# A change to a kernel

A Trainium2 kernel in Tile for eight cores. Each change is traced through the code before it is run; then its result is given, and at the end why.

## The kernel

This version passes the check below. Lines that stand in the diff are not repeated here, as marked.

~~~python
import concourse.bass as bass
# ... lines 2 to 8 stand in the diff
ALU = mybir.AluOpType
AX = mybir.AxisListType
# ... lines 11 to 25 stand in the diff
        tc.tile_pool(name="ptr", bufs=2, space=PSUM) as ptr,
# ... lines 27 to 326 stand in the diff
~~~

## The check

Each version is built for the chip and then run in the instruction-level simulator with its race detector on. The run must end, and the outputs must be finite and agree with the reference within bounds. A version can fail by a data race, a semaphore race, a deadlock, NaN or inf, wrong values, a read of memory that it has not written, or a refusal by the build. The simulator fills memory that was never written with NaN and refuses most reads of bytes that still belong to an earlier tile. Tile gives a tile its slot at its first write; tiles of one tag take their slots in the order in which the code first writes them, while other ready work may be reordered; a deadlock over slots is found when the kernel is built.

## Change 1, to the kernel above

~~~diff
--- before.py
+++ after.py
@@ -2,7 +2,6 @@
 import concourse.tile as tile
 from concourse import mybir
 from concourse.masks import make_identity
-from concourse.kernels.custom_comms.mesh import tile_mesh_allgather_device
 FP = mybir.dt.float32
 BF = mybir.dt.bfloat16
 ACT = mybir.ActivationFunctionType
@@ -11,15 +10,20 @@
 PSUM = bass.MemoryType.PSUM
 GROUP = [list(range(8))]
 EPS = 1e-5
+CORES = ("core_a", "core_b", "hbm")
 def input_shard_spec():
-    return {"L0_attn_x": (("core_a", "core_b", "hbm"), None, None)}
+    return {
+        "L0_attn_x": (CORES, None, None),
+        "L0_attn_f1_w": (CORES, None),
+        "L0_attn_f1_b": (CORES,),
+        "L0_attn_f2_w": (None, CORES),
+        "L0_ffn_W_fc": (CORES, None),
+        "L0_ffn_W_proj": (None, CORES),
+        "L0_ffn_ln_w": (CORES,),
+        "L0_ffn_ln_b": (CORES,),
+    }
 def kernel(tc, ins, outs):
     nc = tc.nc
-    out = outs[0]
-    x = ins["L0_attn_x"]
-    g = lambda n: ins["L0_attn_" + n]
-    wfc, wpj = ins["L0_ffn_W_fc"], ins["L0_ffn_W_proj"]
-    lnw, lnb = ins["L0_ffn_ln_w"], ins["L0_ffn_ln_b"]
     with (
         tc.tile_pool(name="const", bufs=1) as cp,
         tc.tile_pool(name="work", bufs=2) as wp,
@@ -27,300 +31,362 @@
         tc.tile_pool(name="pmm", bufs=4, space=PSUM) as pmm,
         tc.tile_pool(name="psm", bufs=2, space=PSUM) as psm,
     ):
-        xs = cp.tile([128, 4, 256], BF, name="xs")
-        xsrc = x[0, :, :].rearrange("(c p) d -> p c d", p=128)
-        nc.sync.dma_start(xs[:, 0:2, :], xsrc[:, 0:2, :])
-        nc.scalar.dma_start(xs[:, 2:4, :], xsrc[:, 2:4, :])
-        qk = cp.tile([128, 256], BF, name="qk")
-        nc.sync.dma_start(qk[0:64, :], g("q_w")[:, :])
-        nc.scalar.dma_start(qk[64:128, :], g("k_w")[:, :])
-        vw = cp.tile([128, 2, 256], BF, name="vw")
-        nc.sync.dma_start(vw[:], g("v_w")[:, :].rearrange("(k p) d -> p k d", p=128))
-        ow = cp.tile([128, 2, 256], BF, name="ow")
-        nc.scalar.dma_start(ow[:], g("o_w")[:, :].rearrange("(k p) d -> p k d", p=128))
-        vecs = cp.tile([48, 128], BF, name="vecs")
-        nc.vector.memset(vecs[:], 0.0)
-        def vload(r, v, n):
-            nc.gpsimd.dma_start(vecs[r:r + n, :], v[:].rearrange("(k p) -> k p", k=n))
-        qkb = cp.tile([1, 128], BF, name="qkb")
-        vload(0, g("ln1_w"), 2)
-        vload(2, g("ln1_b"), 2)
-        nc.gpsimd.dma_start(qkb[0:1, 0:64], g("q_b")[:].unsqueeze(0))
-        nc.gpsimd.dma_start(qkb[0:1, 64:128], g("k_b")[:].unsqueeze(0))
-        vload(5, g("v_b"), 2)
-        vload(7, g("ln2_w"), 2)
-        vload(9, g("ln2_b"), 2)
-        vload(11, g("f1_b"), 8)
-        f1n = cp.tile([128, 8, 256], BF, name="f1n")
-        nc.sync.dma_start(f1n[:], g("f1_w")[:, :].rearrange("(k p) d -> p k d", p=128))
-        f2n = cp.tile([128, 2, 1024], BF, name="f2n")
-        nc.sync.dma_start(f2n[:], g("f2_w")[:, :].rearrange("(k p) d -> p k d", p=128))
-        fcn = cp.tile([128, 8, 256], BF, name="fcn")
-        nc.sync.dma_start(fcn[:], wfc[:, :].rearrange("(k p) d -> p k d", p=128))
-        pjn = cp.tile([128, 2, 1024], BF, name="pjn")
-        nc.sync.dma_start(pjn[:], wpj[:, :].rearrange("(k p) d -> p k d", p=128))
-        vload(19, lnw, 8)
-        vload(27, lnb, 8)
-        obr = cp.tile([128, 256], BF, name="obr")
-        nc.scalar.dma_start(obr[:], g("o_b")[:].unsqueeze(0).to_broadcast([128, 256]))
-        f2br = cp.tile([128, 256], BF, name="f2br")
-        nc.scalar.dma_start(f2br[:], g("f2_b")[:].unsqueeze(0).to_broadcast([128, 256]))
-        ident = cp.tile([128, 128], BF, name="ident")
-        make_identity(nc, ident[:])
-        mask = cp.tile([128, 128], BF, name="mask")
-        nc.gpsimd.memset(mask[:], 1.0)
-        nc.gpsimd.affine_select(out=mask[:], in_=mask[:], compare_op=ALU.is_ge, fill=0.0, base=0,
-                                pattern=[[1, 128]], channel_multiplier=-1)
-        nhalf = cp.tile([128, 4], FP, name="nhalf")
-        nc.vector.memset(nhalf[:], -0.5)
-        ones = cp.tile([128, 256], BF, name="ones")
-        nc.vector.memset(ones[:], 1.0)
-        vT = cp.tile([128, 48], FP, name="vT")
-        vTb = cp.tile([128, 48], BF, name="vTb")
-        pv = ptr.tile([128, 48], BF, name="pv", tag="tr")
-        nc.tensor.transpose(pv[:], vecs[:], ident[0:48, 0:48])
-        nc.vector.tensor_copy(vT[:], pv[:])
-        nc.vector.tensor_copy(vTb[:], pv[:])
+        body(tc, nc, ins, outs, cp, wp, ptr, pmm, psm)
+def body(tc, nc, ins, outs, cp, wp, ptr, pmm, psm):
+    out = outs[0]
+    x = ins["L0_attn_x"]
+    g = lambda n: ins["L0_attn_" + n]
+    V, S, G, T = nc.vector, nc.scalar, nc.gpsimd, nc.tensor
+    ident = cp.tile([128, 128], BF, name="ident")
+    make_identity(nc, ident[:])
+    nhalf = cp.tile([128, 4], FP, name="nhalf")
+    V.memset(nhalf[:], -0.5)
+    ones = cp.tile([128, 128], BF, name="ones")
+    V.memset(ones[:], 1.0)
+    onesf = cp.tile([128, 128], FP, name="onesf")
+    V.memset(onesf[:], 1.0)
+    epsr = cp.tile([1, 1], FP, name="epsr")
+    V.memset(epsr[:], 1e-6)
+    vt = cp.tile([128, 4, 257], BF, name="vt")
+    V.memset(vt[:, :, 256:257], 1.0)
+    xs = cp.tile([128, 4, 256], BF, name="xs")
+    xsrc = x[0, :, :].rearrange("(c p) d -> p c d", p=128)
+    nc.sync.dma_start(xs[:, 0, :], xsrc[:, 0, :])
+    nc.sync.dma_start(xs[:, 1, :], xsrc[:, 1, :])
+    qk = cp.tile([128, 256], BF, name="qk")
+    nc.sync.dma_start(qk[0:64, :], g("q_w")[:, :])
+    nc.sync.dma_start(qk[64:128, :], g("k_w")[:, :])
+    ow = cp.tile([128, 2, 256], BF, name="ow")
+    nc.sync.dma_start(ow[:], g("o_w")[:, :].rearrange("(k p) d -> p k d", p=128))
+    vw = cp.tile([128, 2, 256], BF, name="vw")
+    nc.sync.dma_start(vw[:], g("v_w")[:, :].rearrange("(k p) d -> p k d", p=128))
+    nc.sync.dma_start(xs[:, 2:4, :], xsrc[:, 2:4, :])
+    fpn = cp.tile([128, 2, 256], BF, name="fpn")
+    nc.sync.dma_start(fpn[:, 0, :], ins["L0_ffn_W_fc"][:, :])
+    nc.sync.dma_start(fpn[:, 1, :].rearrange("p (k h) -> p k h", k=2),
+                      ins["L0_ffn_W_proj"][:, :].rearrange("(k p) h -> p k h", p=128))
+    f1n = cp.tile([128, 256], BF, name="f1n")
+    nc.sync.dma_start(f1n[:], g("f1_w")[:, :])
+    f2n = cp.tile([128, 2, 128], BF, name="f2n")
+    nc.sync.dma_start(f2n[:], g("f2_w")[:, :].rearrange("(k p) h -> p k h", p=128))
+    obr = cp.tile([128, 256], BF, name="obr")
+    nc.sync.dma_start(obr[:], g("o_b")[:].unsqueeze(0).to_broadcast([128, 256]))
+    va = cp.tile([128, 7], BF, name="va")
+    def col(t, i, v, n, eng):
+        eng.dma_start(t[:, i:i + n], v[:].rearrange("(k p) -> p k", k=n))
+    with nc.allow_non_contiguous_dma(reason="vector columns"):
+        col(va, 0, g("ln1_w"), 2, nc.gpsimd)
+        col(va, 2, g("ln1_b"), 2, nc.gpsimd)
+        col(va, 4, g("v_b"), 2, nc.gpsimd)
+        nc.gpsimd.dma_start(va[0:64, 6:7], g("q_b")[:].unsqueeze(1))
+        nc.gpsimd.dma_start(va[64:128, 6:7], g("k_b")[:].unsqueeze(1))
+        vb = cp.tile([128, 7], BF, name="vb")
+        col(vb, 0, g("ln2_w"), 2, nc.sync)
+        col(vb, 2, g("ln2_b"), 2, nc.sync)
+        col(vb, 4, g("f1_b"), 1, nc.sync)
+        col(vb, 5, ins["L0_ffn_ln_w"], 1, nc.sync)
+        col(vb, 6, ins["L0_ffn_ln_b"], 1, nc.sync)
+    f2br = cp.tile([128, 256], BF, name="f2br")
+    nc.sync.dma_start(f2br[:], g("f2_b")[:].unsqueeze(0).to_broadcast([128, 256]))
+    mask = cp.tile([128, 128], BF, name="mask")
+    G.memset(mask[:], 1.0)
+    G.affine_select(out=mask[:], in_=mask[:], compare_op=ALU.is_ge, fill=0.0, base=0,
+                    pattern=[[1, 128]], channel_multiplier=-1)
+    gs = cp.tile([128, 2], FP, name="gs")
+    gr = cp.tile([128, 8, 2], FP, name="gr")
+    m1f = cp.tile([128, 257], FP, name="m1f")
+    w12f = cp.tile([128, 8, 257], FP, name="w12f")
+    m2f = cp.tile([128, 260], FP, name="m2f")
+    w34f = cp.tile([128, 8, 260], FP, name="w34f")
+    m1, w12, m2, w34 = (t[:].bitcast(BF) for t in (m1f, w12f, m2f, w34f))
+    o = [cp.tile([128, 256], BF, name=f"o{c}") for c in range(4)]
+    every = [cp.tile([128, 8, 256], BF, name=f"every{c}") for c in range(4)]
+    with tc.collective(replica_groups=GROUP, sems=7,
+                       shared_outs=[gr[:], w12f[:], w34f[:]] + [e[:] for e in every]) as cc:
+        def bcast(i, dst, src):
+            inc = cc.remote_dma_broadcast_einops(dst, src, remote_sem=cc.sems[i], repeat="R p f -> S p R f")
+            cc.wait_inc(cc.sems[i], inc, acquire=[dst])
+        def stats(src):
+            st = wp.tile([128, 6], FP, name="st", bufs=4)
+            mv = wp.tile([128, 2], FP, name="mv", bufs=6)
+            V.bn_stats(st[:], src)
+            V.bn_aggr(mv[:], st[:])
+            return mv
+        def rstd(var, aff):
+            n = len(aff)
+            t = wp.tile([128, n], FP, name=f"rin{n}", bufs=4)
+            for i, (m_, a_) in enumerate(aff):
+                V.tensor_scalar(t[:, i:i + 1], var, m_, a_, ALU.mult, ALU.add)
+            r = wp.tile([128, n], FP, name=f"rs{n}", bufs=6)
+            G.tensor_tensor(r[:], t[:], nhalf[:, 0:n], ALU.pow)
+            return r
+        def transp(src, dst, copy):
+            p = ptr.tile([128, 2, 128], BF, name="p", tag="tr")
+            for k in range(2):
+                T.transpose(p[:, k, :], src[:, k * 128:(k + 1) * 128], ident[:])
+            copy(dst, p[:])
+        vcopy = V.tensor_copy
+        scopy = S.copy
         qkT = cp.tile([128, 2, 128], BF, name="qkT")
-        p = ptr.tile([128, 2, 128], BF, name="p", tag="tr")
-        for k in range(2):
-            nc.tensor.transpose(p[:, k, :], qk[:, k * 128:(k + 1) * 128], ident[:])
-        nc.scalar.copy(qkT[:], p[:])
+        qkTw = cp.tile([128, 2, 128], BF, name="qkTw")
         woT = cp.tile([128, 2, 256], BF, name="woT")
-        p = ptr.tile([128, 2, 256], BF, name="p", tag="tr")
-        for k in range(2):
-            for m in range(2):
-                nc.tensor.transpose(p[:, k, m * 128:(m + 1) * 128], ow[:, m, k * 128:(k + 1) * 128], ident[:])
-        nc.scalar.copy(woT[:], p[:])
         wvo = cp.tile([128, 2, 256], BF, name="wvo")
-        pw = pmm.tile([128, 2, 256], FP, name="pw", tag="mm")
-        for d in range(2):
-            for k in range(2):
-                nc.tensor.matmul(pw[:, d, :], vw[:, k, d * 128:(d + 1) * 128], woT[:, k, :], start=k == 0, stop=k == 1)
-        nc.scalar.copy(wvo[:], pw[:])
+        wvow = cp.tile([128, 2, 256], BF, name="wvow")
         vbo = cp.tile([1, 256], BF, name="vbo")
-        pb = psm.tile([1, 256], FP, name="pb", tag="sm")
-        for k in range(2):
-            nc.tensor.matmul(pb[:], vTb[:, 5 + k:6 + k], woT[:, k, :], start=k == 0, stop=k == 1)
-        nc.scalar.copy(vbo[:], pb[:])
-        def rstd(var_in, n, nm, aff):
-            t = wp.tile([128, n, len(aff)], FP, name="rin" + nm)
-            for i, (m_, a_) in enumerate(aff):
-                nc.vector.tensor_scalar(t[:, :, i], var_in, m_, a_, ALU.mult, ALU.add)
-            r = wp.tile([128, n, len(aff)], FP, name="rs" + nm)
-            nc.gpsimd.tensor_tensor(r[:].rearrange("p a b -> p (a b)"), t[:].rearrange("p a b -> p (a b)"),
-                                    nhalf[:, 0:n * len(aff)], ALU.pow)
-            return r
+        vaf = cp.tile([128, 7], FP, name="vaf")
+        qkb = cp.tile([128, 2], FP, name="qkb")
+        def prep_qk():
+            p = ptr.tile([128, 2, 128], BF, name="p", tag="tr")
+            for k in range(2):
+                T.transpose(p[:, k, :], qk[:, k * 128:(k + 1) * 128], ident[:])
+            scopy(qkT[:], p[:])
+            vcopy(vaf[:], va[:])
+            for k in range(2):
+                V.tensor_scalar(qkTw[:, k, :], qkT[:, k, :], vaf[:, k:k + 1], None, ALU.mult)
+            pb = psm.tile([128, 1], FP, name="pb", tag="sm")
+            for k in range(2):
+                T.matmul(pb[:], qkT[:, k, :], va[:, 2 + k:3 + k], start=k == 0, stop=k == 1)
+            V.tensor_tensor(qkb[:, 0:1], pb[:], vaf[:, 6:7], ALU.add)
+            V.tensor_scalar(qkb[:, 1:2], qkb[:, 0:1], 1.0, None, ALU.add)
+        def prep_vo():
+            for k in range(2):
+                p = ptr.tile([128, 2, 128], BF, name="p", tag="tr")
+                for m in range(2):
+                    T.transpose(p[:, m, :], ow[:, m, k * 128:(k + 1) * 128], ident[:])
+                (scopy if k == 0 else vcopy)(woT[:, k, :].rearrange("p (m f) -> p m f", m=2), p[:])
+            pw = pmm.tile([128, 2, 256], FP, name="pw", tag="mm")
+            for d in range(2):
+                for k in range(2):
+                    T.matmul(pw[:, d, :], vw[:, k, d * 128:(d + 1) * 128], woT[:, k, :], start=k == 0, stop=k == 1)
+            scopy(wvo[:], pw[:])
+            for d in range(2):
+                V.tensor_scalar(wvow[:, d, :], wvo[:, d, :], vaf[:, d:d + 1], None, ALU.mult)
+            pb = psm.tile([1, 256], FP, name="pb", tag="sm")
+            for k in range(2):
+                T.matmul(pb[:], va[:, 4 + k:5 + k], woT[:, k, :], start=k == 0, stop=False)
+            for k in range(2):
+                T.matmul(pb[:], va[:, 2 + k:3 + k], wvo[:, k, :], start=False, stop=k == 1)
+            scopy(vbo[:], pb[:])
+        xn = cp.tile([128, 4, 256], BF, name="xn")
         y0 = cp.tile([128, 4, 256], BF, name="y0")
-        xn = cp.tile([128, 4, 256], BF, name="xn")
-        xnT = cp.tile([128, 2, 512], BF, name="xnT")
-        phi = cp.tile([64, 2, 512], BF, name="phi")
-        vt = cp.tile([128, 4, 257], BF, name="vt")
-        nc.vector.memset(vt[:, :, 256:257], 1.0)
+        xf = cp.tile([128, 4, 256], BF, name="xf")
         y1 = cp.tile([128, 4, 256], FP, name="y1")
         res = cp.tile([128, 4, 256], FP, name="res")
         hn = cp.tile([128, 4, 256], BF, name="hn")
-        hnT = cp.tile([128, 2, 512], BF, name="hnT")
         x1 = cp.tile([128, 4, 256], FP, name="x1")
         zn = cp.tile([128, 4, 256], BF, name="zn")
-        znT = cp.tile([128, 2, 512], BF, name="znT")
-        def stats(src, h, nm):
-            mv = wp.tile([128, 2, 2], FP, name="mv" + nm)
+        xnT = [cp.tile([128, 2, 128], BF, name=f"xnT{c}") for c in range(4)]
+        hnT = [cp.tile([128, 2, 256], BF, name=f"hnT{c}") for c in range(2)]
+        znT = [cp.tile([128, 2, 256], BF, name=f"znT{c}") for c in range(2)]
+        phq = [cp.tile([64, 128], BF, name=f"phq{c}") for c in range(4)]
+        phk = [cp.tile([64, 128], BF, name=f"phk{c}") for c in range(4)]
+        g1 = [cp.tile([128, 8, 256], BF, name=f"g1{c}") for c in range(2)]
+        g2 = [cp.tile([128, 8, 256], BF, name=f"g2{c}") for c in range(2)]
+        g2s = [cp.tile([128, 8, 256], BF, name=f"g2s{c}") for c in range(2)]
+        def front_ln(c):
+            mv = stats(xs[:, c, :])
+            r = rstd(mv[:, 1:2], [(1.0, EPS), (1.0 + EPS, EPS * EPS)])
+            V.tensor_scalar(xn[:, c, :], xs[:, c, :], mv[:, 0:1], r[:, 1:2], ALU.subtract, ALU.mult)
+            V.tensor_scalar(y0[:, c, :], xs[:, c, :], mv[:, 0:1], r[:, 0:1], ALU.subtract, ALU.mult)
+        def front_t(c):
+            transp(xn[:, c, :], xnT[c][:], scopy)
+        def front_qk(c):
+            pq = pmm.tile([128, 128], FP, name="pq", tag="mm")
+            for k in range(2):
+                T.matmul(pq[:], qkTw[:, k, :], xnT[c][:, k, :], start=k == 0, stop=k == 1)
+            e = wp.tile([128, 128], BF, name="e")
+            S.activation(e[:], pq[:], ACT.Exp, bias=qkb[:, 0:1])
+            V.tensor_scalar(e[:], e[:], 1.0, None, ALU.min)
+            V.scalar_tensor_tensor(phq[c][:], pq[0:64, :], qkb[0:64, 1:2], e[0:64, :], ALU.add, ALU.max)
+            V.scalar_tensor_tensor(phk[c][:], pq[64:128, :], qkb[64:128, 1:2], e[64:128, :], ALU.add, ALU.max)
+        def front_v(c):
+            pv = pmm.tile([128, 256], FP, name="pv", tag="mm")
+            for k in range(2):
+                T.matmul(pv[:], xnT[c][:, k, :], wvow[:, k, :], start=k == 0, stop=False)
+            T.matmul(pv[:], ones[0:1, 0:128], vbo[:], start=False, stop=True)
+            scopy(vt[:, c, 0:256], pv[:])
+        def adds(c):
+            G.tensor_tensor(y0[:, c, :], y0[:, c, :], obr[:], ALU.add)
+            G.tensor_tensor(xf[:, c, :], xs[:, c, :], f2br[:], ALU.add)
+        def attn(c):
+            ps = pmm.tile([128, 4, 128], FP, name="ps", tag="mm")
+            sc = wp.tile([128, 4, 128], BF, name="sc")
+            for j in range(c + 1):
+                T.matmul(ps[:, j, :], phk[j][:], phq[c][:], start=True, stop=True)
+            V.tensor_tensor(sc[:, c, :], ps[:, c, :], mask[:], ALU.mult)
+            if c:
+                scopy(sc[:, 0:c, :], ps[:, 0:c, :])
+            pa = pmm.tile([128, 257], FP, name="pa", tag="mm")
+            for j in range(c + 1):
+                T.matmul(pa[:], sc[:, j, :], vt[:, j, :], start=j == 0, stop=j == c)
+            den = wp.tile([128, 1], FP, name="den")
+            V.tensor_scalar(den[:], pa[:, 256:257], 1e-6, None, ALU.add)
+            rd = wp.tile([128, 1], FP, name="rd")
+            V.reciprocal(rd[:], den[:])
+            V.scalar_tensor_tensor(y1[:, c, :], pa[:, 0:256], rd[:], y0[:, c, :], ALU.mult, ALU.add)
+        def ln2(c):
+            mv = stats(y1[:, c, :])
+            r = rstd(mv[:, 1:2], [(1.0, EPS)])
+            G.tensor_tensor(res[:, c, :], xf[:, c, :], y1[:, c, :], ALU.add)
+            V.tensor_scalar(hn[:, c, :], y1[:, c, :], mv[:, 0:1], r[:, 0:1], ALU.subtract, ALU.mult)
+            transp(hn[:, c, :], hnT[c // 2][:, :, (c % 2) * 128:(c % 2 + 1) * 128], scopy)
+        vbf = cp.tile([128, 7], FP, name="vbf")
+        def gamma_send():
+            V.tensor_reduce(gs[:], fpn[:], axis=AX.X, op=ALU.add, apply_absolute_value=True)
+            bcast(0, gr[:], gs[:])
+        def prep_f12():
+            vcopy(vbf[:], vb[:])
+            p = ptr.tile([128, 2, 128], BF, name="p", tag="tr")
+            for k in range(2):
+                T.transpose(p[:, k, :], f1n[:, k * 128:(k + 1) * 128], ident[:])
+            f1u = wp.tile([128, 2, 128], BF, name="f1u")
+            scopy(f1u[:], p[:])
+            for k in range(2):
+                V.tensor_scalar(m1[:, k * 128:(k + 1) * 128], f1u[:, k, :], vbf[:, k:k + 1], None, ALU.mult)
+            pb = psm.tile([128, 1], FP, name="pb", tag="sm")
+            for k in range(2):
+                T.matmul(pb[:], f1u[:, k, :], vb[:, 2 + k:3 + k], start=k == 0, stop=k == 1)
+            V.tensor_tensor(m1f[:, 256:257], pb[:], vbf[:, 4:5], ALU.add)
+            p = ptr.tile([128, 2, 128], BF, name="p", tag="tr")
+            for m in range(2):
+                T.transpose(p[:, m, :], f2n[:, m, :], ident[:])
+            scopy(m1[:, 256:512].rearrange("p (m f) -> p m f", m=2), p[:])
+            bcast(1, w12f[:], m1f[:])
+        def prep_q():
+            gt = wp.tile([128, 2], FP, name="gt")
+            V.tensor_reduce(gt[:], gr[:].rearrange("p r a -> p a r"), axis=AX.X, op=ALU.add)
+            pg = psm.tile([128, 2], FP, name="pg", tag="sm")
+            T.matmul(pg[:], onesf[:], gt[:], start=True, stop=True)
+            th = wp.tile([128, 2, 2], FP, name="th")
+            n = 0.5 / (1024 * 256)
+            V.tensor_scalar(th[:, 0, :], pg[:], n, 0.5e-6, ALU.mult, ALU.add)
+            V.tensor_scalar(th[:, 1, :], pg[:], -n, -0.5e-6, ALU.mult, ALU.add)
+            a = wp.tile([128, 2, 256], BF, name="a")
+            q = wp.tile([128, 2, 256], BF, name="q")
             for i in range(2):
-                st = wp.tile([128, 6], FP, name="st" + nm, bufs=4)
-                nc.vector.bn_stats(st[:], src[:, 2 * h + i, :])
-                nc.vector.bn_aggr(mv[:, i, :], st[:])
-            return mv
-        def transp(src, dst, h, wcol, bcol):
-            for k in range(2):
-                p = ptr.tile([128, 256], BF, name="p", tag="tr")
-                for i in range(2):
-                    nc.tensor.transpose(p[:, i * 128:(i + 1) * 128], src[:, 2 * h + i, k * 128:(k + 1) * 128], ident[:])
-                d = dst[:, k, h * 256:(h + 1) * 256]
-                if wcol is None:
-                    (nc.vector.tensor_copy if k == 0 else nc.scalar.copy)(d, p[:])
-                elif k == 0:
-                    nc.vector.tensor_scalar(d, p[:], vT[:, wcol + k:wcol + k + 1], vT[:, bcol + k:bcol + k + 1], ALU.mult, ALU.add)
-                else:
-                    nc.scalar.activation(d, p[:], ACT.Identity, bias=vT[:, bcol + k:bcol + k + 1], scale=vT[:, wcol + k:wcol + k + 1])
-        def front(h):
-            mv = stats(xs, h, "0")
-            r = rstd(mv[:, :, 1], 2, "0", [(1.0, EPS), (1.0 + EPS, EPS * EPS)])
-            for i in range(2):
-                c = 2 * h + i
-                nc.vector.tensor_scalar(xn[:, c, :], xs[:, c, :], mv[:, i, 0:1], r[:, i, 1:2], ALU.subtract, ALU.mult)
-            transp(xn, xnT, h, 0, 2)
-            for i in range(2):
-                c = 2 * h + i
-                nc.vector.tensor_scalar(y0[:, c, :], xs[:, c, :], mv[:, i, 0:1], r[:, i, 0:1], ALU.subtract, ALU.mult)
-                nc.gpsimd.tensor_tensor(y0[:, c, :], y0[:, c, :], obr[:], ALU.add)
-            hs = slice(h * 256, (h + 1) * 256)
-            pq = pmm.tile([64, 2, 256], FP, name="pq", tag="mm")
-            for j in range(2):
-                for k in range(2):
-                    nc.tensor.matmul(pq[:, j, :], qkT[:, k, j * 64:(j + 1) * 64], xnT[:, k, hs], start=k == 0, stop=False)
-                nc.tensor.matmul(pq[:, j, :], qkb[:, j * 64:(j + 1) * 64], ones[0:1, 0:256], start=False, stop=True)
-            e = wp.tile([64, 2, 256], BF, name="e")
-            nc.scalar.activation(e[:], pq[:], ACT.Exp)
-            nc.vector.tensor_scalar(e[:], e[:], 1.0, None, ALU.min)
-            nc.vector.scalar_tensor_tensor(phi[:, :, hs], pq[:], 1.0, e[:], ALU.add, ALU.max)
-            for i in range(2):
-                c = 2 * h + i
-                pvv = pmm.tile([128, 256], FP, name="pvv", tag="mm")
-                for k in range(2):
-                    nc.tensor.matmul(pvv[:], xnT[:, k, c * 128:(c + 1) * 128], wvo[:, k, :], start=k == 0, stop=False)
-                nc.tensor.matmul(pvv[:], ones[0:1, 0:128], vbo[:], start=False, stop=True)
-                nc.scalar.copy(vt[:, c, 0:256], pvv[:])
-        sc = cp.tile([128, 4, 512], BF, name="sc")
-        def attn(h):
-            hs = slice(h * 256, (h + 1) * 256)
-            for j in range(2 * h + 2):
-                q0 = max(j * 128, h * 256)
-                n = (h + 1) * 256 - q0
-                ps = pmm.tile([128, 256], FP, name="ps", tag="mm")
-                nc.tensor.matmul(ps[:, 0:n], phi[:, 1, j * 128:(j + 1) * 128], phi[:, 0, q0:q0 + n], start=True, stop=True)
-                if j >= 2 * h:
-                    nc.vector.tensor_tensor(sc[:, j, q0:q0 + 128], ps[:, 0:128], mask[:], ALU.mult)
-                    if n > 128:
-                        nc.scalar.copy(sc[:, j, q0 + 128:q0 + n], ps[:, 128:n])
-                else:
-                    nc.scalar.copy(sc[:, j, q0:q0 + n], ps[:, 0:n])
-            for i in range(2):
-                c = 2 * h + i
-                pa = pmm.tile([128, 257], FP, name="pa", tag="mm")
-                for j in range(c + 1):
-                    nc.tensor.matmul(pa[:], sc[:, j, c * 128:(c + 1) * 128], vt[:, j, :], start=j == 0, stop=j == c)
-                den = wp.tile([128, 1], FP, name="den")
-                nc.vector.tensor_scalar(den[:], pa[:, 256:257], 1e-6, None, ALU.add)
-                rd = wp.tile([128, 1], FP, name="rd")
-                nc.vector.reciprocal(rd[:], den[:])
-                nc.vector.scalar_tensor_tensor(y1[:, c, :], pa[:, 0:256], rd[:], y0[:, c, :], ALU.mult, ALU.add)
-                nc.gpsimd.tensor_tensor(res[:, c, :], xs[:, c, :], f2br[:], ALU.add)
-                nc.gpsimd.tensor_tensor(res[:, c, :], res[:, c, :], y1[:, c, :], ALU.add)
-            mv = stats(y1, h, "1")
-            r = rstd(mv[:, :, 1], 2, "1", [(1.0, EPS)])
-            for i in range(2):
-                c = 2 * h + i
-                nc.vector.tensor_scalar(hn[:, c, :], y1[:, c, :], mv[:, i, 0:1], r[:, i, 0:1], ALU.subtract, ALU.mult)
-            transp(hn, hnT, h, 7, 9)
-        g1 = cp.tile([128, 8, 512], BF, name="g1")
-        g2 = cp.tile([128, 8, 512], BF, name="g2")
-        g2s = cp.tile([128, 8, 512], BF, name="g2s")
-        f1T = cp.tile([128, 2, 1024], BF, name="f1T")
-        f2T = cp.tile([128, 8, 256], BF, name="f2T")
-        fcT = cp.tile([128, 2, 1024], BF, name="fcT")
-        pjT = cp.tile([128, 8, 257], BF, name="pjT")
-        def rows_T(dst, src):
-            for k in range(2):
-                p = ptr.tile([128, 1024], BF, name="p", tag="tr")
-                for b in range(8):
-                    nc.tensor.transpose(p[:, b * 128:(b + 1) * 128], src[:, b, k * 128:(k + 1) * 128], ident[:])
-                nc.scalar.copy(dst[:, k, :], p[:])
-        def cols_T(dst, src, scale_col=None):
-            for b2 in range(2):
-                p = ptr.tile([128, 4, 256], BF, name="p", tag="tr")
-                for b in range(4):
-                    hb = b2 * 4 + b
-                    for m in range(2):
-                        nc.tensor.transpose(p[:, b, m * 128:(m + 1) * 128], src[:, m, hb * 128:(hb + 1) * 128], ident[:])
-                nc.scalar.copy(dst[:, b2 * 4:(b2 + 1) * 4, 0:256], p[:])
-        def quant(src, nm):
-            s = wp.tile([128, 1], FP, name="qs" + nm)
-            flat = src[:].rearrange("p a b -> p (a b)")
-            nc.vector.tensor_reduce(s[:], flat, axis=AX.X, op=ALU.add, apply_absolute_value=True)
-            sb_ = wp.tile([128, 1], BF, name="qb" + nm)
-            onesf = wp.tile([128, 128], FP, name="onesf" + nm)
-            nc.vector.memset(onesf[:], 1.0)
-            pg = psm.tile([128, 1], FP, name="pg", tag="sm")
-            nc.tensor.matmul(pg[:], onesf[:], s[:], start=True, stop=True)
-            t = wp.tile([128, 2], FP, name="qt" + nm)
-            n = 1.0 / (1024 * 256)
-            nc.vector.tensor_scalar(t[:, 0:1], pg[:], 0.5 * n, 0.5e-6, ALU.mult, ALU.add)
-            nc.vector.tensor_scalar(t[:, 1:2], pg[:], -0.5 * n, -0.5e-6, ALU.mult, ALU.add)
-            a = wp.tile([128, 2048], BF, name="qa" + nm)
-            nc.vector.tensor_scalar(a[:], flat, t[:, 1:2], None, ALU.is_lt)
-            q = wp.tile(list(src.shape), BF, name="qq" + nm)
-            nc.vector.scalar_tensor_tensor(q[:].rearrange("p a b -> p (a b)"), flat, t[:, 0:1], a[:], ALU.is_gt, ALU.subtract)
-            return q
-        def ffn1(h):
-            hs = slice(h * 256, (h + 1) * 256)
+                V.tensor_scalar(a[:, i, :], fpn[:, i, :], th[:, 1, i:i + 1], None, ALU.is_lt)
+                V.scalar_tensor_tensor(q[:, i, :], fpn[:, i, :], th[:, 0, i:i + 1], a[:, i, :], ALU.is_gt, ALU.subtract)
+            p = ptr.tile([128, 2, 128], BF, name="p", tag="tr")
+            for k in range(2):
+                T.transpose(p[:, k, :], q[:, 0, k * 128:(k + 1) * 128], ident[:])
+            scopy(m2[:, 0:256].rearrange("p (m f) -> p m f", m=2), p[:])
+            p = ptr.tile([128, 2, 128], BF, name="p", tag="tr")
+            for m in range(2):
+                T.transpose(p[:, m, :], q[:, 1, m * 128:(m + 1) * 128], ident[:])
+            pu = wp.tile([128, 2, 128], BF, name="pu")
+            scopy(pu[:], p[:])
+            V.tensor_scalar(m2[:, 256:512].rearrange("p (m f) -> p m f", m=2), pu[:], vbf[:, 5:6], None, ALU.mult)
+            pc = psm.tile([128, 2, 2], FP, name="pc", tag="sm")
+            for m in range(2):
+                T.matmul(pc[:, m, :], pu[:, m, :], vb[:, 5:7], start=True, stop=True)
+            vcopy(m2f[:, 256:260], pc[:].rearrange("p a b -> p (a b)"))
+            bcast(2, w34f[:], m2f[:])
+        csr = cp.tile([128, 256], FP, name="csr")
+        lbr = cp.tile([128, 256], FP, name="lbr")
+        identf = cp.tile([128, 128], FP, name="identf")
+        vcopy(identf[:], ident[:])
+        def rows():
+            ct = wp.tile([128, 4], FP, name="ct")
+            V.tensor_reduce(ct[:], w34f[:, :, 256:260].rearrange("p r a -> p a r"), axis=AX.X, op=ALU.add)
+            pr = psm.tile([128, 2, 2, 128], FP, name="pr", tag="sm")
+            for t in range(2):
+                for m in range(2):
+                    T.matmul(pr[:, t, m, :], ct[:, 2 * m + t:2 * m + t + 1].to_broadcast([128, 128]), identf[:],
+                             start=True, stop=True)
+            vcopy(csr[:], pr[:, 0, :, :].rearrange("p a b -> p (a b)"))
+            vcopy(lbr[:], pr[:, 1, :, :].rearrange("p a b -> p (a b)"))
+        def ffn1_up(h):
             for b in range(8):
                 p = pmm.tile([128, 256], FP, name="pf", tag="mm")
                 for k in range(2):
-                    nc.tensor.matmul(p[:], f1T[:, k, b * 128:(b + 1) * 128], hnT[:, k, hs], start=k == 0, stop=k == 1)
-                nc.scalar.activation(g1[:, b, hs], p[:], ACT.Gelu, bias=vT[:, 11 + b:12 + b])
-            for i in range(2):
-                c = 2 * h + i
-                p = pmm.tile([128, 256], FP, name="pf2", tag="mm")
-                for b in range(8):
-                    nc.tensor.matmul(p[:], g1[:, b, c * 128:(c + 1) * 128], f2T[:, b, :], start=b == 0, stop=b == 7)
-                nc.vector.tensor_tensor(x1[:, c, :], p[:], res[:, c, :], ALU.add)
-            mv = stats(x1, h, "2")
-            r = rstd(mv[:, :, 1], 2, "2", [(1.0, EPS)])
-            for i in range(2):
-                c = 2 * h + i
-                nc.vector.tensor_scalar(zn[:, c, :], x1[:, c, :], mv[:, i, 0:1], r[:, i, 0:1], ALU.subtract, ALU.mult)
-            transp(zn, znT, h, None, None)
-        o = cp.tile([128, 4, 256], BF, name="o")
-        csr = cp.tile([128, 256], FP, name="csr")
-        lbr = cp.tile([128, 256], FP, name="lbr")
-        def ffn2(h):
-            hs = slice(h * 256, (h + 1) * 256)
+                    T.matmul(p[:], w12[:, b, k * 128:(k + 1) * 128], hnT[h][:, k, :], start=k == 0, stop=k == 1)
+                S.activation(g1[h][:, b, :], p[:], ACT.Gelu, bias=w12f[:, b, 256:257])
+        def ffn1_down(c):
+            h, cs = c // 2, slice((c % 2) * 128, (c % 2 + 1) * 128)
+            p = pmm.tile([128, 256], FP, name="pf2", tag="mm")
+            for b in range(8):
+                T.matmul(p[:], g1[h][:, b, cs], w12[:, b, 256:512], start=b == 0, stop=b == 7)
+            V.tensor_tensor(x1[:, c, :], p[:], res[:, c, :], ALU.add)
+            mv = stats(x1[:, c, :])
+            r = rstd(mv[:, 1:2], [(1.0, EPS)])
+            V.tensor_scalar(zn[:, c, :], x1[:, c, :], mv[:, 0:1], r[:, 0:1], ALU.subtract, ALU.mult)
+            transp(zn[:, c, :], znT[h][:, :, cs], vcopy)
+        def addlb(c):
+            G.tensor_tensor(x1[:, c, :], x1[:, c, :], lbr[:], ALU.add)
+        def ffn2_up(h):
             for b in range(0, 8, 2):
                 p = pmm.tile([128, 2, 256], FP, name="pg", tag="mm")
                 for bb in range(2):
                     for k in range(2):
-                        nc.tensor.matmul(p[:, bb, :], fcT[:, k, (b + bb) * 128:(b + bb + 1) * 128], znT[:, k, hs], start=k == 0, stop=k == 1)
-                nc.scalar.activation(g2[:, b:b + 2, hs], p[:], ACT.Gelu)
-                nc.vector.tensor_tensor(g2s[:, b:b + 2, hs], g2[:, b:b + 2, hs], g2[:, b:b + 2, hs], ALU.mult)
-            for i in range(2):
-                c = 2 * h + i
-                cs = slice(c * 128, (c + 1) * 128)
-                p = pmm.tile([128, 258], FP, name="pp", tag="mm")
-                for b in range(8):
-                    nc.tensor.matmul(p[:, 0:257], g2[:, b, cs], pjT[:, b, :], start=b == 0, stop=b == 7)
-                psq = psm.tile([128, 1], FP, name="psq", tag="sm")
-                for b in range(8):
-                    nc.tensor.matmul(psq[:], g2s[:, b, cs], ones[:, 0:1], start=b == 0, stop=b == 7)
-                mu = wp.tile([128, 2], FP, name="mu")
-                nc.vector.tensor_scalar(mu[:, 0:1], p[:, 256:257], -1.0 / 1024, None, ALU.mult)
-                m2 = wp.tile([128, 2], FP, name="m2")
-                nc.vector.tensor_tensor(m2[:, 0:1], mu[:, 0:1], mu[:, 0:1], ALU.mult)
-                nc.vector.scalar_tensor_tensor(m2[:, 1:2], psq[:], 1.0 / 1024, m2[:, 0:1], ALU.mult, ALU.subtract)
-                nc.vector.tensor_scalar(m2[:, 0:1], m2[:, 1:2], 0.0, EPS, ALU.max, ALU.add)
-                rr = wp.tile([128, 1], FP, name="rr")
-                nc.gpsimd.tensor_tensor(rr[:], m2[:, 0:1], nhalf[:, 0:1], ALU.pow)
-                t = wp.tile([128, 256], FP, name="t")
-                nc.vector.scalar_tensor_tensor(t[:], csr[:], mu[:, 0:1], p[:, 0:256], ALU.mult, ALU.add)
-                nc.vector.scalar_tensor_tensor(o[:, c, :], t[:], rr[:], x1[:, c, :], ALU.mult, ALU.add)
-        front(0)
-        front(1)
+                        T.matmul(p[:, bb, :], w34[:, b + bb, k * 128:(k + 1) * 128], znT[h][:, k, :], start=k == 0, stop=k == 1)
+                S.activation(g2[h][:, b:b + 2, :], p[:], ACT.Gelu)
+                V.tensor_tensor(g2s[h][:, b:b + 2, :], g2[h][:, b:b + 2, :], g2[h][:, b:b + 2, :], ALU.mult)
+        def ffn2_down(c):
+            h, cs = c // 2, slice((c % 2) * 128, (c % 2 + 1) * 128)
+            psq = psm.tile([128, 2], FP, name="psq", tag="sm")
+            for b in range(8):
+                T.matmul(psq[:, 0:1], g2[h][:, b, cs], ones[:, 0:1], start=b == 0, stop=b == 7)
+            for b in range(8):
+                T.matmul(psq[:, 1:2], g2s[h][:, b, cs], ones[:, 0:1], start=b == 0, stop=b == 7)
+            p = pmm.tile([128, 256], FP, name="pp", tag="mm")
+            for b in range(8):
+                T.matmul(p[:], g2[h][:, b, cs], w34[:, b, 256:512], start=b == 0, stop=b == 7)
+            mu = wp.tile([128, 1], FP, name="mu")
+            V.tensor_scalar(mu[:], psq[:, 0:1], -1.0 / 1024, None, ALU.mult)
+            q2 = wp.tile([128, 3], FP, name="q2")
+            V.tensor_tensor(q2[:, 0:1], mu[:], mu[:], ALU.mult)
+            V.scalar_tensor_tensor(q2[:, 1:2], psq[:, 1:2], 1.0 / 1024, q2[:, 0:1], ALU.mult, ALU.subtract)
+            V.tensor_scalar(q2[:, 2:3], q2[:, 1:2], 0.0, EPS, ALU.max, ALU.add)
+            rr = wp.tile([128, 1], FP, name="rr")
+            G.tensor_tensor(rr[:], q2[:, 2:3], nhalf[:, 0:1], ALU.pow)
+            t = wp.tile([128, 256], FP, name="t")
+            V.scalar_tensor_tensor(t[:], csr[:], mu[:], p[:], ALU.mult, ALU.add)
+            V.scalar_tensor_tensor(o[c][:], t[:], rr[:], x1[:, c, :], ALU.mult, ALU.add)
+            bcast(3 + c, every[c][:], o[c][:])
+            nc.sync.dma_start(out[:, c * 128:(c + 1) * 128, :].rearrange("r p d -> p r d"), every[c][:])
+        front_ln(0)
+        prep_qk()
+        front_ln(1)
+        front_t(0)
+        front_qk(0)
+        prep_vo()
+        front_t(1)
+        front_qk(1)
+        front_v(0)
+        adds(0)
         attn(0)
-        rows_T(f1T, f1n)
-        cols_T(f2T, f2n)
+        front_ln(2)
+        front_v(1)
+        gamma_send()
+        adds(1)
         attn(1)
-        fcq = quant(fcn, "f")
-        rows_T(fcT, fcq)
-        pjq = quant(pjn, "p")
-        cols_T(pjT, pjq)
-        pr = psm.tile([128, 256], FP, name="pr", tag="sm")
-        for b in range(8):
-            nc.tensor.matmul(pr[:], vTb[:, 27 + b:28 + b].to_broadcast([128, 128]), pjT[:, b, 0:256], start=b == 0, stop=b == 7)
-        nc.vector.tensor_copy(lbr[:], pr[:])
-        for b in range(8):
-            nc.vector.tensor_scalar(pjT[:, b, 0:256], pjT[:, b, 0:256], vT[:, 19 + b:20 + b], None, ALU.mult)
-        nc.vector.memset(pjT[:, :, 256:257], 1.0)
-        pr = psm.tile([128, 256], FP, name="pr", tag="sm")
-        for b in range(8):
-            nc.tensor.matmul(pr[:], ones[:, 0:128], pjT[:, b, 0:256], start=b == 0, stop=b == 7)
-        nc.vector.tensor_copy(csr[:], pr[:])
-        ffn1(0)
-        ffn1(1)
+        front_ln(3)
+        front_t(2)
+        front_qk(2)
+        ln2(0)
+        prep_f12()
+        front_v(2)
+        adds(2)
+        front_t(3)
+        front_qk(3)
+        ln2(1)
+        attn(2)
+        front_v(3)
+        adds(3)
+        prep_q()
+        ln2(2)
+        attn(3)
+        ln2(3)
+        ffn1_up(0)
+        ffn1_up(1)
+        ffn1_down(0)
+        ffn1_down(1)
+        rows()
+        ffn1_down(2)
+        ffn1_down(3)
         for c in range(4):
-            nc.gpsimd.tensor_tensor(x1[:, c, :], x1[:, c, :], lbr[:], ALU.add)
-        ffn2(0)
-        ffn2(1)
-        every = cp.tile([128, 8, 1024], BF, name="every")
-        tile_mesh_allgather_device(tc, every[:], o[:].rearrange("p a b -> p (a b)"), "R p f -> S p R f", replica_groups=GROUP)
-        nc.sync.dma_start(out[:, :, :].rearrange("r (c p) d -> p r c d", p=128),
-                          every[:].rearrange("p r (c d) -> p r c d", c=4))
+            addlb(c)
+        ffn2_up(0)
+        ffn2_up(1)
+        for c in range(4):
+            ffn2_down(c)
~~~

### Trace

1. The hunks in order.
 - Imports: the mesh allgather helper goes.
 - Shard spec: f1_w, f1_b, f2_w, W_fc, W_proj and ffn ln_w/ln_b become one eighth per core.
 - `body`: the loads land in new `va`, `vb`, `fpn`, `f1n`, `f2n`.
 - New `gs/gr`, `m1f/w12f`, `m2f/w34f`, `o[c]/every[c]`, and a `tc.collective` with 7 semaphores.
 - Attention front: work is per 128-row chunk; ln1 is folded into `qkTw`, `wvow`, `qkb`, `vbo`.
 - Weights: each core prepares its own slice and broadcasts it.
 - FFN: it reads `w12`/`w34`; the output goes out in four broadcasts.

2. Shapes of the shards. W_fc [1024,256] over 8 gives [128,256] into `fpn[:, 0, :]`. W_proj [256,1024] gives [256,128] into `fpn[:, 1, :]` viewed as (k h), k=2, 256 elements. f2_w gives [256,128] into `f2n[128,2,128]`. f1_b and ffn ln_w/ln_b are 128 long, one column each. `va` columns 0-1, 2-3, 4-5 and 6 (two halves of 64) are all written; `vb` 0-1, 2-3, 4, 5, 6 likewise. No column is read unwritten.

3. Does any HWDGE load now cast? `vb` moves from the gpsimd queue to sync, and the Trainium skill's DMA page says a cast needs SWDGE. The old code loaded `x`, `o_b` and the weights into BF tiles from sync or scalar, so those are BF in DRAM. Nothing printed gives the ln vectors another dtype.

4. PSUM: `ptr` 2 + `pmm` 4 + `psm` 2 = 8 banks. Largest tiles: `pw` 2·256·4 = 2048 bytes, `ps` 4·128·4 = 2048, `pr` 2·2·128·4 = 2048; each fits a bank. SBUF: `every` 16 KiB, `g1/g2/g2s` 24 KiB, `w12f`+`w34f` about 16 KiB, the rest some 45 KiB; far below the limit.

5. Bitcast offsets. `m1f` has 257 fp32, so `m1` has 514 BF. `m1[:, 0:256]` covers fp32 0-127, `m1[:, 256:512]` covers 128-255, and `m1f[:, 256:257]` takes the bias. All 257 words are written before `bcast(1, ...)`. `m2f`: 0-127, 128-255, then `m2f[:, 256:260]` from `pc`, four values. Full again. On the receiver `w12[:, b, 256:512]` and `w12f[:, b, 256:257]` match.

6. Broadcasts. `bcast` uses sems 0, 1, 2 and 3+c for c=0..3, so 0 to 6, each once: no increment of one transfer can meet another's wait. Every wait carries `acquire=[dst]`, ordering readers of `gr`, `w12f`, `w34f` and `every[c]`. Are sources overwritten in flight? `gs`, `m1f`, `m2f` and each `o[c]` are written for one send only, in a bufs=1 pool. Destinations have no local writer. All cores run the same order and send before waiting, so no cross-core cycle shows. The collective's inside is not printed.

7. Front values. `pq` is [128,128], q in rows 0-63 and k in 64-127. Is the fold right? q = Wq(xn·w + b) + q_b; `qkTw` holds W·w and `qkb[:, 0:1]` holds Wb + q_b. `e` = min(exp(x),1), and (pq + qkb + 1) max e equals elu+1. For `phk` the inputs start at partition 64 (PSUM tensor, `e`, scalar) and the output at 0. The SBUF input and its scalar share a quadrant, so the skill's VectorE hang condition of two differing SBUF tensors is not met. `vbo` gathers v_b·Wo and ln1_b·`wvo` in four matmuls, start only at the first and stop at the last.

8. `attn(c)`: `ps[:, j, :]` for j=0..c are single start/stop matmuls in one bank. By the PSUM page a start clears bits, not data, so earlier blocks survive. At c=0 only `sc[:, 0, :]` is written and read; at c=2 blocks 0-1 come from scalar and 2 masked; at c=3 blocks 0-2 and 3. VectorE and ScalarE both read that bank; Tile serializes same-bank pairs of two engines on one tensor. Unwritten blocks of `sc` are never read.

9. `psq` holds two groups in one bank: column 0 with 8 matmuls, then column 1. Could column 1's start cut column 0 short? That needs the second group to open before b=7 of the first. Both are TensorE writes into one tile and keep queue order, and the code finishes column 0 first. After that, clearing the bits leaves its sum intact.

10. Program order against consumers. `attn(1)` follows `front_qk(1)`, `front_v(1)`, `adds(1)`; `attn(2)` follows `front_qk(2)`, `front_v(2)`, `adds(2)`; `attn(3)` follows `front_v(3)`, `adds(3)`. `prep_q` uses `vbf` from `prep_f12`, earlier. `ffn1_up(0)` follows `ln2(0)` and `ln2(1)`; `ffn1_up(1)` follows `ln2(3)`. `rows` precedes `addlb`. In tag "mm", `pa` follows its `ps`, and no later tile feeds an earlier one. "tr" and "sm" tiles are drained by copies right after their matmuls. The longest-held work tile, `mv`, has 6 slots and is read within its own function. No slot cycle appears.

11. Quantisation. `gt` sums `gr` over 8 ranks; `onesf` sums partitions, giving total |W| for both matrices. n = 0.5/(1024·256) matches the old 0.5·n. `q` = (w>th) − (w<−th), as before. `pu` is [hidden, m, d]; scaled by `vbf[:, 5:6]` it is the proj operand. `pc[:, m, :]` gives ln_w and ln_b sums per d, stored as 2m+t; `rows` reads `2 * m + t`. Against `identf` the broadcast column yields ct[f] on every row: csr for t=0, lbr for t=1. `csr` now sums unrounded products while `w34` holds rounded ones; only the mean term sees that small difference.

12. Output: `every[c]` [128,8,256] goes to rows c·128 to c·128+127 of each r, c=0..3, covering 512 rows once. GpSimd operands (`y0`, `xf`, `res`, `x1`, `lbr`, the pow inputs) are all SBUF.

13. No fault was met. The riskiest new access is FFN1's read of remotely written `w12f` through the bitcast `w12`; `cc.wait_inc(cc.sems[i], inc, acquire=[dst])` closes it, with one semaphore per transfer. What remains is the collective's unseen internals and added BF rounding in the folded weights. The forecast is a pass.

Verdict before the run: it passes the check (chance of passing: 77 in 100).

### Result

The version passed the check.

## Why change 1 passed

A near version produced NaN or inf:

~~~text
concourse.bass_interp.WorkerFailure: Worker process crashed during simulation: 4 (exit code 1), 5 (exit code 1), 6 (exit code 1)
Worker 4 raised bass_rust.NonfiniteError: m1_163 has 1 nan elements, 0.0015199416342412452%
(The other workers' errors are in this exception's `raised`, and on stderr.)
~~~

From that version to this one (the hunks that bear on the fault; 4 others are left out):

~~~diff
--- before.py
+++ after.py
@@ -95,12 +95,13 @@
     gs = cp.tile([128, 2], FP, name="gs")
     gr = cp.tile([128, 8, 2], FP, name="gr")
-    m1 = cp.tile([128, 514], BF, name="m1")
-    w12 = cp.tile([128, 8, 514], BF, name="w12")
-    m2 = cp.tile([128, 520], BF, name="m2")
-    w34 = cp.tile([128, 8, 520], BF, name="w34")
+    m1f = cp.tile([128, 257], FP, name="m1f")
+    w12f = cp.tile([128, 8, 257], FP, name="w12f")
+    m2f = cp.tile([128, 260], FP, name="m2f")
+    w34f = cp.tile([128, 8, 260], FP, name="w34f")
+    m1, w12, m2, w34 = (t[:].bitcast(BF) for t in (m1f, w12f, m2f, w34f))
     o = [cp.tile([128, 256], BF, name=f"o{c}") for c in range(4)]
     every = [cp.tile([128, 8, 256], BF, name=f"every{c}") for c in range(4)]
     with tc.collective(replica_groups=GROUP, sems=7,
-                       shared_outs=[gr[:], w12[:], w34[:]] + [e[:] for e in every]) as cc:
+                       shared_outs=[gr[:], w12f[:], w34f[:]] + [e[:] for e in every]) as cc:
         def bcast(i, dst, src):
             inc = cc.remote_dma_broadcast_einops(dst, src, remote_sem=cc.sems[i], repeat="R p f -> S p R f")
@@ -246,10 +247,10 @@
             for k in range(2):
                 T.matmul(pb[:], f1u[:, k, :], vb[:, 2 + k:3 + k], start=k == 0, stop=k == 1)
-            V.tensor_tensor(m1[:, 512:514].bitcast(FP), pb[:], vbf[:, 4:5], ALU.add)
+            V.tensor_tensor(m1f[:, 256:257], pb[:], vbf[:, 4:5], ALU.add)
             p = ptr.tile([128, 2, 128], BF, name="p", tag="tr")
             for m in range(2):
                 T.transpose(p[:, m, :], f2n[:, m, :], ident[:])
             scopy(m1[:, 256:512].rearrange("p (m f) -> p m f", m=2), p[:])
-            bcast(1, w12[:], m1[:])
+            bcast(1, w12f[:], m1f[:])
         def prep_q():
             gt = wp.tile([128, 2], FP, name="gt")
@@ -279,6 +280,6 @@
             for m in range(2):
                 T.matmul(pc[:, m, :], pu[:, m, :], vb[:, 5:7], start=True, stop=True)
-            vcopy(m2[:, 512:520].bitcast(FP), pc[:].rearrange("p a b -> p (a b)"))
-            bcast(2, w34[:], m2[:])
+            vcopy(m2f[:, 256:260], pc[:].rearrange("p a b -> p (a b)"))
+            bcast(2, w34f[:], m2f[:])
         csr = cp.tile([128, 256], FP, name="csr")
         lbr = cp.tile([128, 256], FP, name="lbr")
~~~

The easiest place to break was the packed message `m1`: bfloat16 weights in its first 512 elements, one fp32 bias in the last four bytes. The near version declares it `m1 = cp.tile([128, 514], BF, name="m1")`, writes the bias through `m1[:, 512:514].bitcast(FP)` and sends `m1[:]` as bfloat16. Read so, the lower half of an fp32 bias is arbitrary mantissa bits. If bits 7 to 14 of the word are all ones, that half reads as inf or NaN, though the bias is finite.

The message fits: 128·514 = 65,792 elements, and 1/65,792 is 0.0015199 percent, one element of `m1`. The reading instruction is not named; likely it is the broadcast's source read.

The passing version declares `m1f = cp.tile([128, 257], FP, name="m1f")` and sends `m1f[:]`. As fp32, the bias is itself. A word of two bfloat16 weights takes its exponent from its upper half, a finite weight, so it is finite. Bfloat16 reads stay within columns 0 to 511. `m2f` does the same for its four sums.

The rule, a non-finite test in the dtype of the read, is inferred from the message's element count. The near version on a chip is not run.

The trace in hindsight. Step 5 came nearest: its offsets are right (257 words, 514 halves). Yet it checked only the offsets and that every word is written, not what dtype the send is tested in; step 13 closes on `acquire=[dst]`, which orders reads and does not touch this risk.

Step 4 is false in "the rest some 45 KiB": the remaining constant tiles and the larger work tiles come to about 62 KiB, total about 119 KiB, so it still fits. Step 10 is false in "drained by copies right after their matmuls": `psq` is read by `V.tensor_scalar` and `V.scalar_tensor_tensor`, after eight further matmuls into `pp`. Step 11 is false in its last sentence: `pu` holds only -1, 0 and 1 and `vbf` is a copy of bfloat16 values, so each product in `w34` is exact and rounding makes no difference between it and `csr`.

Step 3 rested on input dtypes that are not printed, step 6 on the collective's unseen inside; the pass settles both for the simulator.

To carry over. When a change packs fp32 words beside bfloat16 data in one tile, check which dtype the tile and the whole-tile send use: fp32 words read as bfloat16 halves can show NaN, while finite bfloat16 pairs read as fp32 stay finite.
